# A change to a kernel

A Trainium2 kernel in Tile for eight cores. Each change is traced through the code before it is run; then its result is given, and at the end why.

## The inputs

From the reference program:

~~~python
kernel_name = 'mk_flamingo_gated_d1_seqx_r8_34ac9a'
~~~

The reference program's inputs, by name, type and shape, before any split over the cores:

~~~text
x: bfloat16 [16, 128, 256]
ctx_2048: bfloat16 [16, 128, 256]
g_xattn: bfloat16 [1]
g_ffn: bfloat16 [1]
L0_xattn_ssm_kernel: bfloat16 [16, 256]
L0_xattn_D: bfloat16 [16]
L0_ffn_w_norm: bfloat16 [256]
L0_ffn_w_router: bfloat16 [256, 32]
L0_ffn_w_gate: bfloat16 [32, 256, 176]
L0_ffn_w_up: bfloat16 [32, 256, 176]
L0_ffn_w_down: bfloat16 [32, 176, 256]
L0_ffn_sw_gate: bfloat16 [256, 704]
L0_ffn_sw_up: bfloat16 [256, 704]
L0_ffn_sw_down: bfloat16 [704, 256]
L0_ffn_w_shared_gate: bfloat16 [256, 1]
~~~

## The kernel

This version passes the check below.

~~~python
from concourse import mybir, bass
from concourse.masks import make_identity
BF = mybir.dt.bfloat16
F32 = mybir.dt.float32
F16 = mybir.dt.float16
U16 = mybir.dt.uint16
U8 = mybir.dt.uint8
I32 = mybir.dt.int32
ALU = mybir.AluOpType
ACT = mybir.ActivationFunctionType
ALL = ("core_a", "core_b", "hbm")
FT = [(0, 128), (128, 128), (256, 128), (384, 128), (512, 128), (640, 64)]
def bc(a, dim, n):
    shp = list(a.shape)
    shp[dim] = n
    return a.broadcast_to(shp)
def input_shard_spec():
    return {
        "x": (None, ALL, None),
        "ctx_2048": (None, ALL, None),
        "L0_xattn_ssm_kernel": (ALL, None),
        "L0_xattn_D": (ALL,),
        "L0_ffn_w_gate": (ALL, None, None),
        "L0_ffn_w_up": (ALL, None, None),
        "L0_ffn_w_down": (ALL, None, None),
    }
def kernel(tc, ins, outs):
    nc = tc.nc
    out = outs[0]
    G = [list(range(8))]
    pid = nc.partition_id()
    def kernel(sb, cp, psum_mm, psum_tr, psum_acc, every, mall, yall, fin):
        v, s, g, te, sy = nc.vector, nc.scalar, nc.gpsimd, nc.tensor, nc.sync
        def T(shape, dt=BF, name=None, pool=sb):
            return pool.tile(shape, dt, name=name)
        def mm(name="mm"):
            return psum_mm.tile([128, 512], F32, name=name, tag="mm")
        def tr(shape, dt, name="tr"):
            return psum_tr.tile(shape, dt, name=name, tag="tr")
        def acc(name="acc"):
            return psum_acc.tile([128, 512], F32, name=name, tag="acc")
        rows = lambda a, t: a[:, :, :].rearrange("b r l -> (b r) l")[t * 128:(t + 1) * 128, :]
        rows2 = lambda a: a[:, :, :].rearrange("b r l -> (b r) l").rearrange("(t p) l -> p t l", t=2)
        kp = nc.dram_tensor("kp", [2, 384], BF)
        ka = kp.ap()
        ctx_sb = T([128, 2, 256], name="ctx_sb")
        x_sb = T([128, 2, 256], name="x_sb")
        wz = T([128, 512], name="wz")
        Dsb = T([128, 2], name="Dsb")
        gg = T([128, 2], name="gg")
        Tk = T([128, 2, 256], name="Tk")
        wr = T([128, 2, 33], name="wr")
        wn = T([128, 2], name="wn")
        swg = T([128, 2, 704], name="swg")
        swu = T([128, 2, 704], name="swu")
        swd = T([128, 6, 256], name="swd")
        wg = T([128, 4, 2, 176], name="wg")
        wu = T([128, 4, 2, 176], name="wu")
        wd = T([88, 4, 2, 256], name="wd")
        dum = T([128, 2], F32, name="dum")
        sy.dma_start(out=ctx_sb[:], in_=rows2(ins["ctx_2048"]))
        s.dma_start(out=ka[:, 128:384], in_=ins["L0_xattn_ssm_kernel"][:, :])
        zer = T([2, 128], name="zer")
        v.memset(zer[:], 0.0)
        sy.dma_start(out=x_sb[:], in_=rows2(ins["x"]))
        sy.dma_start(out=ka[:, 0:128], in_=zer[:])
        sy.dma_start(out=Dsb[:], in_=bc(ins["L0_xattn_D"][:].unsqueeze(0), 0, 128))
        sy.dma_start(out=gg[:, 0:1], in_=bc(ins["g_xattn"][:].unsqueeze(0), 0, 128))
        sy.dma_start(out=gg[:, 1:2], in_=bc(ins["g_ffn"][:].unsqueeze(0), 0, 128))
        sy.dma_start(out=Tk[:], in_=bass.AP(tensor=ka.tensor, offset=ka.offset + 1, ap=[[1, 128], [384, 2], [1, 256]]))
        sy.dma_start(out=wr[:, :, 0:32], in_=ins["L0_ffn_w_router"][:, :].rearrange("(k p) e -> p k e", k=2))
        sy.dma_start(out=wr[:, :, 32:33], in_=ins["L0_ffn_w_shared_gate"][:, :].rearrange("(k p) e -> p k e", k=2))
        sy.dma_start(out=wn[:], in_=ins["L0_ffn_w_norm"][:].rearrange("(k p) -> p k", k=2))
        sy.dma_start(out=swg[:], in_=ins["L0_ffn_sw_gate"][:, :].rearrange("(k p) f -> p k f", k=2))
        sy.dma_start(out=swu[:], in_=ins["L0_ffn_sw_up"][:, :].rearrange("(k p) f -> p k f", k=2))
        sd = ins["L0_ffn_sw_down"]
        sy.dma_start(out=swd[:, 0:5, :], in_=sd[0:640, :].rearrange("(k p) d -> p k d", k=5))
        sy.dma_start(out=swd[0:64, 5, :], in_=sd[640:704, :])
        sy.dma_start(out=wg[:], in_=ins["L0_ffn_w_gate"][:, :, :].rearrange("e (k p) f -> p e k f", k=2))
        sy.dma_start(out=wu[:], in_=ins["L0_ffn_w_up"][:, :, :].rearrange("e (k p) f -> p e k f", k=2))
        sy.dma_start(out=wd[:], in_=ins["L0_ffn_w_down"][:, :, :].rearrange("e (k p) d -> p e k d", k=2))
        v.memset(dum[:], 0.0)
        v.memset(wz[:], 0.0)
        s.activation(dum[:], dum[:], ACT.Tanh)
        ident = T([128, 128], name="ident")
        make_identity(nc, ident[:])
        id32 = T([128, 128], F32, name="id32")
        id16 = T([128, 128], F16, name="id16")
        mhalf = T([128, 2], F32, name="mhalf")
        ones = T([128, 128], name="ones")
        TR = T([128, 128], name="TR")
        Z = T([128, 240], name="Z")
        anti = T([128, 128], name="anti")
        av32 = T([128, 128], F32, name="av32")
        sel = lambda o, i, pat, base, cm: g.affine_select(out=o, in_=i, pattern=pat, compare_op=ALU.is_ge, fill=0.0, base=base, channel_multiplier=cm)
        v.memset(ones[:], 1.0)
        v.memset(av32[:], 1.0 / 256)
        v.memset(anti[:], 0.0)
        v.memset(mhalf[:], -0.5)
        v.tensor_copy(id32[:], ident[:])
        v.tensor_copy(id16[:], ident[:])
        g.affine_select(out=anti[:], in_=anti[:], compare_op=ALU.not_equal, fill=1.0, base=-127, pattern=[[1, 128]], channel_multiplier=1)
        iota16 = T([128, 128, 14], name="iota16")
        g.iota(iota16[:], pattern=[[1, 128], [0, 14]], base=1, channel_multiplier=0, allow_small_or_imprecise_dtypes=True)
        iop = T([128, 1], F32, name="iop")
        g.iota(iop[:], pattern=[[0, 1]], base=1, channel_multiplier=1, allow_small_or_imprecise_dtypes=True)
        rst = T([128, 4, 16], name="rst")
        v.memset(rst[:], 1.0)
        v.memset(rst[:, :, 0:1], 0.0)
        v.memset(Z[:, 0:112], 0.0)
        v.memset(Z[:, 128:240], 1.0)
        def warm(n):
            w = mm("wps")
            for i in range(n):
                te.matmul(w[:], wz[:, 0:128], wz[:], start=True, stop=True)
        warm(4)
        tg = T([128, 2], F32, name="tg")
        crev = T([128, 2, 256], name="crev")
        ca = T([128, 2, 256], name="ca")
        cb = T([128, 2, 256], name="cb")
        kab = [[T([128, 2, 16, 16], name=f"k{w}_{t}") for t in range(2)] for w in range(3)]
        kT2, ka2, kb2 = kab
        for t in range(2):
            c0 = ctx_sb[:, t, 127:128]
            rv = bass.AP(tensor=c0.tensor, offset=c0.offset, ap=[list(c0.ap[0]), [128, 2], [-1, 128]])
            v.tensor_copy(crev[:, t].rearrange("p (a c) -> p a c", a=2), rv)
        v.tensor_scalar(ca[:].bitcast(U16), crev[:].bitcast(U16), 0xFFE0, None, ALU.bitwise_and)
        v.tensor_tensor(cb[:], crev[:], ca[:], ALU.subtract)
        for n, (t, w) in enumerate(((0, 0), (0, 1), (0, 2), (1, 0), (1, 2), (1, 1))):
            pool_, tag_ = ((psum_tr, "tr"), (psum_tr, "tr"), (psum_acc, "acc"), (psum_acc, "acc"), (psum_mm, "mm"), (psum_mm, "mm"))[n]
            pk = pool_.tile([128, 256], BF, name="kT", tag=tag_)
            for lb in range(2):
                te.transpose(pk[:, lb * 128:(lb + 1) * 128], (crev, ca, cb)[w][:, t, lb * 128:(lb + 1) * 128], ident[:])
            src = bc(pk[:].rearrange("p (b j) -> p b j", j=8).unsqueeze(2), 2, 2)
            s.activation(kab[w][t][:].rearrange("p l b (u j) -> p (l b) u j", u=2), src, ACT.Copy, scale=0.25)
            if n == 2:
                s.activation(tg[:], gg[:], ACT.Tanh)
        warm(7)
        st = T([128, 2, 6], F32, name="st")
        mv = T([128, 2, 2], F32, name="mv")
        rt = T([128, 2], F32, name="rt")
        AD = T([128, 2, 128], F16, name="AD")
        for t in range(2):
            v.bn_stats(st[:, t, :], x_sb[:, t, :])
        for t in range(2):
            v.bn_aggr(mv[:, t, :], st[:, t, :])
        v.tensor_scalar(rt[:], mv[:, :, 1], 1e-5, None, ALU.add)
        g.tensor_scalar(AD[:, 0, :], anti[:], Dsb[:, 0:1], None, ALU.mult)
        g.tensor_tensor(rt[:], rt[:], mhalf[:], ALU.pow)
        g.tensor_scalar(AD[:, 1, :], anti[:], Dsb[:, 1:2], None, ALU.mult)
        kv = [[[T([128, 16, 8, 8], F16, name=f"kv{t}{lb}{w}") for w in range(2)] for lb in range(2)] for t in range(2)]
        def mkkv(eng, t, lb, w):
            in0 = bc(kT2[t][:, lb, :, 0:8].unsqueeze(2), 2, 8)
            b0 = (ka2, kb2)[w][t][:, lb, :, 0:8]
            in1 = bass.AP(tensor=b0.tensor, offset=b0.offset, ap=[list(b0.ap[0]), [16, 16], [1, 8], [1, 8]])
            eng.tensor_tensor(kv[t][lb][w][:], in0, in1, ALU.mult)
        TA = T([128, 2, 128], F16, name="TA")
        q = [T([128, 256], F32, name=f"q{t}") for t in range(2)]
        qT2 = [T([128, 2, 16, 16], F32, name=f"qT2_{t}") for t in range(2)]
        pq = [None, None]
        def mkqn(t):
            s.activation(q[t][:], x_sb[:, t, :], ACT.Identity, scale=rt[:, t:t + 1], bias=qb[:, t:t + 1])
        def mkq(t):
            pq[t] = tr([128, 256], F32, "qT")
            for lb in range(2):
                te.transpose(pq[t][:, lb * 128:(lb + 1) * 128], q[t][:, lb * 128:(lb + 1) * 128], id32[:])
            src = bc(pq[t][:].rearrange("p (b j) -> p b j", j=8).unsqueeze(2), 2, 2)
            s.copy(qT2[t][:].rearrange("p l b (u j) -> p (l b) u j", u=2), src)
        qb = T([128, 2], F32, name="qb")
        wnf = T([128, 2], F32, name="wnf")
        mkkv(v, 0, 0, 0)
        mkkv(v, 0, 0, 1)
        v.tensor_scalar(rt[:], rt[:], tg[:, 0:1], 16.0, ALU.mult, ALU.mult)
        v.scalar_tensor_tensor(qb[:], mv[:, :, 0], -1.0, rt[:], ALU.mult, ALU.mult)
        v.tensor_tensor(TA[:], Tk[:, :, 0:128], AD[:], ALU.add)
        mkqn(0)
        mkkv(g, 1, 0, 1)
        mkkv(g, 1, 1, 1)
        mkkv(v, 0, 1, 0)
        mkkv(v, 0, 1, 1)
        mkkv(v, 1, 0, 0)
        v.tensor_scalar(wnf[:], wn[:], (1 + 1e-6) ** -0.5, None, ALU.mult)
        x1T = [acc(f"x1T{t}") for t in range(2)]
        prod = [[T([128, 8, 128], F32, name=f"prod{t}{lo}") for lo in range(2)] for t in range(2)]
        pad = [[T([128, 4, 128], F32, name=f"pad{t}{lo}") for lo in range(2)] for t in range(2)]
        Cs = {}
        def cmm(t, lo, h):
            Cs[t, lo, h] = C = mm("C")
            kvh = lambda lb, w: kv[t][lb][w][:].rearrange("p (b h) d j -> p b h (d j)", h=2)[:, :, h, :]
            Cv = C[:].rearrange("p (b c) -> p b c", b=8)
            terms = [(TA[:, h, :], lo, w) for w in range(2)]
            if lo == 1:
                terms = [(Tk[:, h, 128:256], 0, w) for w in range(2)] + terms
            for i, (st_, lb, w) in enumerate(terms):
                te.matmul(Cv, st_, kvh(lb, w), start=(i == 0), stop=(i == len(terms) - 1))
        def cprod(t, lo, h):
            C = Cs[t, lo, h]
            b0 = qT2[t][:, lo, h, 0:8]
            qv = bass.AP(tensor=b0.tensor, offset=b0.offset, ap=[list(b0.ap[0]), [32, 8], [1, 8], [1, 8]])
            pv = prod[t][lo][:].rearrange("p d (b h j) -> p b h d j", b=8, h=2)[:, :, h]
            v.tensor_tensor(pv, C[:].rearrange("p (b d j) -> p b d j", b=8, d=8), qv, ALU.mult)
        def conv(t, lo, h):
            cmm(t, lo, h)
            cprod(t, lo, h)
        def fold(eng, t, lo, h):
            hv = lambda a: a.rearrange("p d (b h j) -> p d b h j", b=8, h=2)[:, :, :, h]
            eng.tensor_tensor(hv(pad[t][lo][:]), hv(prod[t][lo][:, 0:4]), hv(prod[t][lo][:, 4:8]), ALU.add)
        def fold2(eng, t, lo):
            eng.tensor_tensor(pad[t][lo][:, 0:2], pad[t][lo][:, 0:2], pad[t][lo][:, 2:4], ALU.add)
        def dsum(t, lo):
            if (t, lo) in ((0, 0), (1, 1)):
                for k in range(2):
                    te.matmul(x1T[t][:, k * 128:(k + 1) * 128], x_sb[:, t, k * 128:(k + 1) * 128], ident[:], start=(k == 0), stop=False)
            nd = 4 if (t, lo) == (0, 1) else 2
            for d in range(nd):
                te.matmul(x1T[t][:, lo * 128:(lo + 1) * 128], id32[:], pad[t][lo][:, d, :], start=False, stop=(d == nd - 1 and lo != t))
        wr32 = T([128, 2, 33], F32, name="wr32")
        wrc = T([128, 2, 33], F32, name="wrc")
        cmm(0, 0, 0)
        mkq(0)
        mkqn(1)
        cmm(0, 0, 1)
        cprod(0, 0, 0)
        fold(g, 0, 0, 0)
        cprod(0, 0, 1)
        fold(g, 0, 0, 1)
        fold2(g, 0, 0)
        for k in range(2):
            s.activation(wr32[:, k, :], wr[:, k, :], ACT.Copy, scale=wnf[:, k:k + 1])
        mkkv(v, 1, 1, 0)
        cmm(0, 1, 0)
        cmm(0, 1, 1)
        mkq(1)
        cprod(0, 1, 0)
        fold(g, 0, 1, 0)
        cprod(0, 1, 1)
        fold(g, 0, 1, 1)
        conv(1, 0, 0)
        fold(g, 1, 0, 0)
        conv(1, 0, 1)
        fold(g, 1, 0, 1)
        fold2(g, 1, 0)
        conv(1, 1, 0)
        conv(1, 1, 1)
        fold(v, 1, 1, 0)
        fold(v, 1, 1, 1)
        fold2(v, 1, 1)
        dsum(0, 0)
        dsum(0, 1)
        wm = tr([128, 512], F32, "wm")
        for k in range(2):
            te.matmul(wm[:, 0:33], av32[:], wr32[:, k, :], start=(k == 0), stop=(k == 1))
        v.tensor_tensor(wrc[:], wr32[:], bc(wm[:, 0:33].unsqueeze(1), 1, 2), ALU.subtract)
        sel(TR[:], ones[:], [[1, 128]], 0, -1)
        v.tensor_copy(Z[:, 112:128], TR[:, bass.ds(pid * 16, 16)])
        x1s = [T([128, 256], F32, name=f"x1s{t}") for t in range(2)]
        xT = [T([128, 256], F32, name=f"xT{t}") for t in range(2)]
        lg = [None, None]
        st2 = T([128, 2, 6], F32, name="st2")
        mv2 = T([128, 2, 2], F32, name="mv2")
        rr = [T([128, 1], F32, name=f"rr{t}") for t in range(2)]
        xh = [T([128, 256], F16, name=f"xh{t}") for t in range(2)]
        m8 = [T([128, 8], F32, name=f"m8_{t}") for t in range(2)]
        nm = [T([128, 1], F32, name=f"nm{t}") for t in range(2)]
        mask = [T([128, 32], name=f"mask{t}") for t in range(2)]
        rp = T([128, 2, 32], F32, name="rp")
        lgs = [T([128, 1], F32, name=f"lgs{t}") for t in range(2)]
        x1 = [None, None]
        def xback(t):
            x1[t] = mm("x1")
            for k in range(2):
                te.transpose(x1[t][:, k * 128:(k + 1) * 128], xT[t][:, k * 128:(k + 1) * 128], id32[:])
        def logits(t):
            lg[t] = tr([128, 512], F32, "lg")
            for k in range(2):
                te.matmul(lg[t][:, 0:33], xT[t][:, k * 128:(k + 1) * 128], wrc[:, k, :], start=(k == 0), stop=(k == 1))
        def stats(t):
            v.bn_stats(st2[:, t, :], x1[t][:, 0:256])
            v.bn_aggr(mv2[:, t, :], st2[:, t, :])
            v.tensor_scalar(rr[t][:], mv2[:, t, 1:2], 1e-11 / (1 + 1e-6), None, ALU.add)
            g.tensor_tensor(rr[t][:], rr[t][:], mhalf[:, 0:1], ALU.pow)
        def bcast(dst, src, sem):
            inc = cp.remote_dma_broadcast_einops(dst[:], src[:], remote_sem=cp.sems[sem], repeat="R (b r) l -> S (R r) b l", sizes={"b": 8, "r": 16})
            cp.wait_inc(cp.sems[sem], inc, acquire=[dst[:]])
        def topk(t):
            l32 = lg[t][:, 0:32]
            v.max(m8[t][:], l32)
            v.memset(m8[t][:, 4:8], 3.0e38)
            v.match_replace(rp[:, t, :], m8[t][:], l32, 3.2e38)
            v.tensor_scalar(mask[t][:], rp[:, t, :], 3.1e38, None, ALU.is_ge)
        nb = T([128, 1], F32, name="nb")
        def norm(t):
            if t == 0:
                v.tensor_scalar(xh[t][:], x1[t][:, 0:256], mv2[:, t, 0:1], rr[t][:, 0:1], ALU.subtract, ALU.mult)
                return
            s.activation(xh[t][:], x1[t][:, 0:256], ACT.Identity, scale=rr[t][:, 0:1], bias=nb[:, 0:1])
        def negmax(t):
            v.tensor_scalar(nm[t][:], m8[t][:, 0:1], rr[t][:, 0:1], -1.0, ALU.mult, ALU.mult)
        ex = T([128, 2, 32], F32, name="ex")
        es = T([128, 2], F32, name="es")
        gs = T([128, 2], F32, name="gs")
        px = [None, None]
        xnT = [T([128, 2, 128], F16, name=f"xnT{t}") for t in range(2)]
        def expo(t):
            s.activation(ex[:, t, :], lg[t][:, 0:32], ACT.Exp, scale=rr[t][:, 0:1], bias=nm[t][:, 0:1], accum_out=es[:, t:t + 1])
            s.copy(lgs[t][:], lg[t][:, 32:33])
        def xntr(t):
            px[t] = psum_mm.tile([128, 2, 128], F16, name="xnTp", tag="mm")
            for k in range(2):
                te.transpose(px[t][:, k, :], xh[t][:, k * 128:(k + 1) * 128], id16[:])
        hs = [[T([128, 2, 128], name=f"hs{t}{fp}") for fp in range(3)] for t in range(2)]
        gu = {}
        def up(t, fp):
            gu[t, fp] = G_ = mm("gu")
            for i in range(2):
                f0, fs = FT[fp * 2 + i]
                for w, wt_ in enumerate((swg, swu)):
                    o = (w * 2 + i) * 128
                    for k in range(2):
                        te.matmul(G_[0:fs, o:o + 128], wt_[:, k, f0:f0 + fs], xnT[t][:, k, :], start=(k == 0), stop=(k == 1))
        def act(t, fp):
            G_ = gu[t, fp]
            sg = sb.tile([128, 256], BF, name="sg", tag="sg", bufs=3)
            hv = hs[t][fp][:].rearrange("p i c -> p (i c)")
            for r0, r1, c1 in ([(0, 128, 256)] if fp < 2 else [(0, 64, 256), (64, 128, 128)]):
                s.activation(sg[r0:r1, 0:c1], G_[r0:r1, 0:c1], ACT.Silu)
            for r0, r1, c1 in ([(0, 128, 256)] if fp < 2 else [(0, 64, 256), (64, 128, 128)]):
                v.tensor_tensor(hv[r0:r1, 0:c1], G_[r0:r1, 256:256 + c1], sg[r0:r1, 0:c1], ALU.mult)
        s.copy(xT[0][:], x1T[0][:, 0:256])
        dsum(1, 1)
        dsum(1, 0)
        s.copy(xT[1][:], x1T[1][:, 0:256])
        logits(0)
        xback(0)
        logits(1)
        xback(1)
        v.max(m8[0][:], lg[0][:, 0:32])
        v.memset(m8[0][:, 4:8], 3.0e38)
        v.bn_stats(st2[:, 0, :], x1[0][:, 0:256])
        v.match_replace(rp[:, 0, :], m8[0][:], lg[0][:, 0:32], 3.2e38)
        v.bn_aggr(mv2[:, 0, :], st2[:, 0, :])
        v.tensor_scalar(mask[0][:], rp[:, 0, :], 3.1e38, None, ALU.is_ge)
        v.tensor_scalar(rr[0][:], mv2[:, 0, 1:2], 1e-11 / (1 + 1e-6), None, ALU.add)
        g.tensor_tensor(rr[0][:], rr[0][:], mhalf[:, 0:1], ALU.pow)
        bcast(mall[0], mask[0], 0)
        topk(1)
        bcast(mall[1], mask[1], 1)
        s.copy(x1s[0][:], x1[0][:, 0:256])
        warm(5)
        norm(0)
        bcast(every[0], xh[0], 2)
        stats(1)
        g.tensor_scalar(nb[:], mv2[:, 1, 0:1], rr[1][:, 0:1], -1.0, ALU.mult, ALU.mult)
        negmax(0)
        expo(0)
        norm(1)
        bcast(every[1], xh[1], 3)
        s.copy(x1s[1][:], x1[1][:, 0:256])
        M2 = T([128, 4, 16], name="M2")
        I2 = T([128, 4, 16], name="I2")
        for t in range(2):
            v.tensor_copy(M2[:, :, t * 8:(t + 1) * 8], mall[t][:, :, bass.ds(pid * 4, 4)].rearrange("p b e -> p e b"))
        fl = lambda a: a[:].rearrange("p a b -> p (a b)")
        v.tensor_tensor_scan(fl(I2), fl(rst), fl(M2), 0.0, ALU.mult, ALU.add)
        negmax(1)
        expo(1)
        pw = T([128, 2, 4, 8, 2], name="pw")
        po = acc("po")
        for t in range(2):
            for b in range(8):
                te.matmul(po[:, t * 32:t * 32 + 32], Z[:, 112 - 16 * b:240 - 16 * b], mall[t][:, b, :], start=(t == 0 and b == 0), stop=False)
        for b in range(8):
            te.matmul(po[:, 32:64], ones[:], mall[0][:, b, :], start=False, stop=(b == 7))
        pp = acc("pp")
        pos = pp[:, 0:64].rearrange("p (e b) -> p e b", b=16)
        te.matmul(pos, TR[:], M2[:], start=True, stop=False)
        te.matmul(pos[:, :, 1:16], ones[:], I2[:, :, 0:15], start=False, stop=True)
        posx = T([128, 16, 4], name="posx")
        v.scalar_tensor_tensor(posx[:].rearrange("p b e -> p e b"), pos, 200.0, M2[:], ALU.min, ALU.mult)
        xntr(0)
        for k in range(2):
            s.activation(xnT[0][:, k, :], px[0][:, k, :], ACT.Copy, scale=wnf[:, k:k + 1])
        up(0, 0)
        xntr(1)
        for k in range(2):
            s.activation(xnT[1][:, k, :], px[1][:, k, :], ACT.Copy, scale=wnf[:, k:k + 1])
        Pt = {}
        xe_ps = [None, None]
        xeT = [[T([128, 2, 128], F16, name=f"xeT{ep}{k}") for k in range(2)] for ep in range(2)]
        def mkP(ep, b0, b1):
            Pt[ep, b0] = P = T([128, 128, b1 - b0, 2], name=f"P{ep}_{b0}")
            in0 = bc(posx[:, b0:b1, ep * 2:ep * 2 + 2].unsqueeze(1), 1, 128)
            v.tensor_tensor(P[:], in0, iota16[:].rearrange("p s (a e) -> p s a e", e=2)[:, :, 0:b1 - b0, :], ALU.is_equal)
            for b in range(b0, b1):
                Pt[ep, b] = P[:, :, b - b0, :]
        def gather(ep, b0, b1):
            if b0 == 0:
                xe_ps[ep] = mm(f"xe{ep}")
            for b in range(b0, b1):
                for k in range(2):
                    te.matmul(xe_ps[ep][:, k * 256:(k + 1) * 256].rearrange("p (s e) -> p s e", e=2), every[b // 8][:, b % 8, k * 128:(k + 1) * 128], Pt[ep, b], start=(b == 0 and k == 0), stop=(b == 12 and k == 1))
        def rest():
            with tc.If(need < 128):
                for ep in range(2):
                    mkP(ep, 13, 16)
                for ep in range(2):
                    gather(ep, 13, 16)
        def xevac(ep):
            s.activation(xeT[ep][0][:], xe_ps[ep][:, 0:256].rearrange("p (s e) -> p e s", e=2), ACT.Copy, scale=wnf[:, 0:1])
            v.tensor_scalar(xeT[ep][1][:], xe_ps[ep][:, 256:512].rearrange("p (s e) -> p e s", e=2), wnf[:, 1:2], None, ALU.mult)
        re_ = lambda a: a.rearrange("p (R e) -> p R e", e=4)
        for t in range(2):
            v.scalar_tensor_tensor(pw[:, 0, :, :, t].rearrange("p e R -> p R e"), re_(po[:, t * 32:t * 32 + 32]), 200.0, re_(mask[t][:]), ALU.min, ALU.mult)
        mkP(0, 0, 4)
        v.reciprocal(es[:], es[:])
        for t in range(2):
            v.tensor_scalar(pw[:, 1, :, :, t].rearrange("p e R -> p R e"), ex[:, t, :].rearrange("p (R e) -> p R e", e=4), es[:, t:t + 1], tg[:, 1:2], ALU.mult, ALU.mult)
        cnt = T([128, 1], I32, name="cnt")
        v.tensor_reduce(cnt[96:128, :], pos[96:128, :, 12], axis=mybir.AxisListType.X, op=ALU.min)
        up(0, 1)
        pT_ps = tr([128, 128], BF, "pT")
        te.transpose(pT_ps[:], pw[:].rearrange("p i e R t -> p (i e R t)"), ident[:])
        pT8 = T([64, 128], U8, name="pT8")
        wT = T([128, 128], name="wT")
        s.copy(pT8[:], pT_ps[0:64, :])
        s.copy(wT[64:128, :], pT_ps[64:128, :])
        pd = nc.dram_tensor("pd", [64, 128], U8)
        wdr = nc.dram_tensor("wdr", [64, 128], BF)
        pda, wda = pd.ap(), wdr.ap()
        sy.dma_start(out=pda[:, :], in_=pT8[:])
        s.dma_start(out=wda[:, :], in_=wT[64:128, :])
        s.activation(dum[:], dum[:], ACT.Silu)
        pB, wB = [None] * 4, [None] * 4
        def rowload(dst, a, e):
            w = dst is wB
            dst[e] = sb.tile([128, 8, 2, 128], BF if w else U8, name="wB" if w else "pB", tag="wB" if w else "pB", bufs=3)
            sy.dma_start(out=dst[e][:].rearrange("p R t k -> p (R t k)"), in_=bass.AP(tensor=a.tensor, offset=a.offset + e * 2048, ap=[[0, 128], [1, 2048]]))
        for dst, a, e in ((pB, pda, 0), (pB, pda, 3), (wB, wda, 0), (wB, wda, 3), (pB, pda, 1), (wB, wda, 1)):
            rowload(dst, a, e)
        mkP(0, 4, 9)
        mkP(0, 9, 13)
        mkP(1, 0, 1)
        gather(0, 0, 12)
        gather(1, 0, 1)
        need = nc.values_load(cnt[127:128, 0:1], engines=[mybir.EngineType.PE, mybir.EngineType.DVE])
        rest()
        act(0, 0)
        gather(0, 12, 13)
        xevac(0)
        mkP(1, 1, 7)
        act(0, 1)
        up(0, 2)
        mkP(1, 7, 13)
        r1 = T([128, 2], F32, name="r1")
        b1 = T([128, 2], F32, name="b1")
        b2 = T([128, 2], F32, name="b2")
        gl = T([128, 2], F32, name="gl")
        base = [T([128, 256], F32, name=f"base{t}") for t in range(2)]
        g.tensor_scalar(r1[:], mv2[:, :, 1], 1e-5, None, ALU.add)
        g.tensor_tensor(r1[:], r1[:], mhalf[:], ALU.pow)
        g.tensor_scalar(b1[:], r1[:], tg[:, 1:2], None, ALU.mult)
        g.tensor_tensor(b2[:], b1[:], mv2[:, :, 0], ALU.mult)
        g.tensor_scalar(b2[:], b2[:], -1.0, None, ALU.mult)
        g.tensor_scalar(b1[:], b1[:], 1.0, None, ALU.add)
        for t in range(2):
            g.tensor_scalar(gl[:, t:t + 1], lgs[t][:], rr[t][:, 0:1], None, ALU.mult)
        s.activation(gs[:], gl[:], ACT.Tanh, scale=0.5)
        g.tensor_scalar(gs[:], gs[:], 0.5, 0.5, ALU.mult, ALU.add)
        g.tensor_scalar(gs[:], gs[:], tg[:, 1:2], None, ALU.mult)
        y = [T([128, 256], name=f"y{e}") for e in range(4)]
        incy = [None] * 4
        gue = [None] * 4
        he = [None] * 4
        shp = [acc(f"shp{t}") for t in range(2)]
        def sdown(t):
            for fi, (f0, fs) in enumerate(FT):
                te.matmul(shp[t][:, 0:256], hs[t][fi // 2][0:fs, fi % 2, :], swd[0:fs, fi, :], start=(fi == 0), stop=(fi == 5))
        def addbase(t):
            v.scalar_tensor_tensor(base[t][:], shp[t][:, 0:256], gs[:, t:t + 1], base[t][:], ALU.mult, ALU.add)
        def eup(e):
            gue[e] = mm("gue")
            for w, wt_ in enumerate((wg, wu)):
                for ft in range(2):
                    for k in range(2):
                        o = (w * 2 + ft) * 128
                        te.matmul(gue[e][0:88, o:o + 128], wt_[:, e, k, ft * 88:(ft + 1) * 88], xeT[e // 2][k][:, e % 2, :], start=(k == 0), stop=(k == 1))
        def eact(e):
            sge = sb.tile([88, 256], BF, name="sge", tag="sge", bufs=2)
            he[e] = sb.tile([88, 256], BF, name="he", tag="he", bufs=2)
            s.activation(sge[:], gue[e][0:88, 0:256], ACT.Silu)
            v.tensor_tensor(he[e][:], gue[e][0:88, 256:512], sge[:], ALU.mult)
        def edown(e):
            yp = mm("yp")
            for ft in range(2):
                te.matmul(yp[:, 0:256], he[e][:, ft * 128:(ft + 1) * 128], wd[:, e, ft, :], start=(ft == 0), stop=(ft == 1))
            s.copy(y[e][:], yp[:, 0:256])
            incy[e] = cp.remote_dma_broadcast_einops(yall[e][:], y[e][:], remote_sem=cp.sems[4 + e], repeat="R p f -> S p R f")
            cp.wait_inc(cp.sems[4 + e], incy[e], acquire=[yall[e][:]])
        PT = [T([128, 8, 2, 128], name=f"PT{e}") for e in range(4)]
        def mkPT(e, part=0):
            if e < 3:
                v.scalar_tensor_tensor(PT[e][:], pB[e][:], iop[:, 0:1], wB[e][:], ALU.is_equal, ALU.mult)
            elif part == 0:
                g.tensor_scalar(PT[e][:], pB[e][:], iop[:, 0:1], None, ALU.is_equal)
            else:
                g.tensor_tensor(PT[e][:], PT[e][:], wB[e][:], ALU.mult)
        def combine(e, t):
            for R in range(8):
                te.matmul(op[t][:, 0:256], PT[e][:, R, t, :], yall[e][:, R, :], start=(e == 0 and R == 0), stop=(e == 3 and R == 7))
        def finish(t):
            res = T([128, 256], name=f"res{t}")
            v.tensor_tensor(res[:], op[t][:, 0:256], base[t][:], ALU.add)
            incf = cp.remote_dma_broadcast_einops(fin[t][:], res[:], remote_sem=cp.sems[8 + t], repeat="R (b r) l -> S (R r) b l", sizes={"b": 8, "r": 16})
            cp.wait_inc(cp.sems[8 + t], incf, acquire=[fin[t][:]])
            sy.dma_start(out=out[t * 8:(t + 1) * 8, :, :].rearrange("b p l -> p b l"), in_=fin[t][:])
        eup(0)
        eact(0)
        act(0, 2)
        gather(1, 1, 7)
        up(1, 0)
        eup(1)
        eact(1)
        act(1, 0)
        mkPT(0)
        rowload(pB, pda, 2)
        rowload(wB, wda, 2)
        gather(1, 7, 13)
        up(1, 1)
        mkPT(3, 0)
        edown(0)
        edown(1)
        mkPT(3, 1)
        xevac(1)
        act(1, 1)
        up(1, 2)
        mkPT(1)
        eup(2)
        eact(2)
        eup(3)
        eact(3)
        act(1, 2)
        mkPT(2)
        sdown(0)
        op = [tr([128, 512], F32, f"op{t}") for t in range(2)]
        combine(0, 0)
        edown(2)
        edown(3)
        for t in range(2):
            s.activation(base[t][:], x1s[t][:], ACT.Identity, scale=b1[:, t:t + 1], bias=b2[:, t:t + 1])
        addbase(0)
        combine(0, 1)
        combine(1, 0)
        combine(1, 1)
        sdown(1)
        addbase(1)
        combine(2, 0)
        combine(3, 0)
        finish(0)
        combine(2, 1)
        combine(3, 1)
        finish(1)
    with tc.sbuf_pool(name="sb", bufs=1) as sb, tc.psum_pool(name="pmm", bufs=4) as psum_mm, tc.psum_pool(name="ptr", bufs=2) as psum_tr, tc.psum_pool(name="pacc", bufs=2) as psum_acc:
        every = [sb.tile([128, 8, 256], F16, name=f"every{t}") for t in range(2)]
        mall = [sb.tile([128, 8, 32], BF, name=f"mall{t}") for t in range(2)]
        yall = [sb.tile([128, 8, 256], BF, name=f"yall{e}") for e in range(4)]
        fin = [sb.tile([128, 8, 256], BF, name=f"fin{t}") for t in range(2)]
        with tc.collective(replica_groups=G, shared_outs=[a[:] for a in every + mall + yall + fin], sems=10) as cp:
            with tc.manual_schedule():
                kernel(sb, cp, psum_mm, psum_tr, psum_acc, every, mall, yall, fin)
~~~

## The check

Each version is built for the chip and then run in the instruction-level simulator with its race detector on. The run must end, and the outputs must be finite and agree with the reference within bounds. A version can fail by a data race, a semaphore race, a deadlock, NaN or inf, wrong values, a read of memory that it has not written, or a refusal by the build. The simulator fills memory that was never written with NaN and refuses most reads of bytes that still belong to an earlier tile. Tile gives a tile its slot at its first write; tiles of one tag take their slots in the order in which the code first writes them, while other ready work may be reordered; a deadlock over slots is found when the kernel is built. The race detector takes semaphore waits and drains, with what follows from them, as order. Queue order serves between TensorE's matmuls and transposes, except in the row-tile case below; on another engine it does not order a compute instruction's write after an earlier compute instruction's read, whatever the distance. It also counts as data races, when nothing orders them, two engines on one PSUM bank and 32-partition quadrant, reads included; two matmuls from different row tiles of one tiling mode into one bank and quadrant; and two Pool instructions in which different Q7 cores both read or both write the same 16 partitions, the cores being counted from each operand's start partition. A wait on an engine's compute instruction covers its earlier compute instructions. Most reads of SBUF or PSUM bytes last written under another tensor's name are refused, padding included.

## Change 1, to the kernel above

~~~diff
--- before.py
+++ after.py
@@ -303,7 +303,6 @@
         xnT = [T([128, 2, 128], F16, name=f"xnT{t}") for t in range(2)]
         def expo(t):
             s.activation(ex[:, t, :], lg[t][:, 0:32], ACT.Exp, scale=rr[t][:, 0:1], bias=nm[t][:, 0:1], accum_out=es[:, t:t + 1])
-            s.copy(lgs[t][:], lg[t][:, 32:33])
         def xntr(t):
             px[t] = psum_mm.tile([128, 2, 128], F16, name="xnTp", tag="mm")
             for k in range(2):
@@ -352,10 +351,6 @@
         stats(1)
         g.tensor_scalar(nb[:], mv2[:, 1, 0:1], rr[1][:, 0:1], -1.0, ALU.mult, ALU.mult)
         negmax(0)
-        expo(0)
-        norm(1)
-        bcast(every[1], xh[1], 3)
-        s.copy(x1s[1][:], x1[1][:, 0:256])
         M2 = T([128, 4, 16], name="M2")
         I2 = T([128, 4, 16], name="I2")
         for t in range(2):
@@ -363,27 +358,29 @@
         fl = lambda a: a[:].rearrange("p a b -> p (a b)")
         v.tensor_tensor_scan(fl(I2), fl(rst), fl(M2), 0.0, ALU.mult, ALU.add)
         negmax(1)
-        expo(1)
         pw = T([128, 2, 4, 8, 2], name="pw")
         po = acc("po")
-        for t in range(2):
+        def pomm(t):
             for b in range(8):
                 te.matmul(po[:, t * 32:t * 32 + 32], Z[:, 112 - 16 * b:240 - 16 * b], mall[t][:, b, :], start=(t == 0 and b == 0), stop=False)
+        pomm(0)
+        xntr(0)
+        for k in range(2):
+            s.activation(xnT[0][:, k, :], px[0][:, k, :], ACT.Copy, scale=wnf[:, k:k + 1])
+        expo(0)
+        expo(1)
+        norm(1)
+        bcast(every[1], xh[1], 3)
+        pomm(1)
         for b in range(8):
             te.matmul(po[:, 32:64], ones[:], mall[0][:, b, :], start=False, stop=(b == 7))
+        up(0, 0)
         pp = acc("pp")
         pos = pp[:, 0:64].rearrange("p (e b) -> p e b", b=16)
         te.matmul(pos, TR[:], M2[:], start=True, stop=False)
         te.matmul(pos[:, :, 1:16], ones[:], I2[:, :, 0:15], start=False, stop=True)
         posx = T([128, 16, 4], name="posx")
         v.scalar_tensor_tensor(posx[:].rearrange("p b e -> p e b"), pos, 200.0, M2[:], ALU.min, ALU.mult)
-        xntr(0)
-        for k in range(2):
-            s.activation(xnT[0][:, k, :], px[0][:, k, :], ACT.Copy, scale=wnf[:, k:k + 1])
-        up(0, 0)
-        xntr(1)
-        for k in range(2):
-            s.activation(xnT[1][:, k, :], px[1][:, k, :], ACT.Copy, scale=wnf[:, k:k + 1])
         Pt = {}
         xe_ps = [None, None]
         xeT = [[T([128, 2, 128], F16, name=f"xeT{ep}{k}") for k in range(2)] for ep in range(2)]
@@ -412,14 +409,21 @@
         for t in range(2):
             v.scalar_tensor_tensor(pw[:, 0, :, :, t].rearrange("p e R -> p R e"), re_(po[:, t * 32:t * 32 + 32]), 200.0, re_(mask[t][:]), ALU.min, ALU.mult)
         mkP(0, 0, 4)
+        warm(4)
+        gather(0, 0, 4)
+        xntr(1)
+        for k in range(2):
+            s.activation(xnT[1][:, k, :], px[1][:, k, :], ACT.Copy, scale=wnf[:, k:k + 1])
+        for t in range(2):
+            s.copy(lgs[t][:], lg[t][:, 32:33])
         v.reciprocal(es[:], es[:])
         for t in range(2):
             v.tensor_scalar(pw[:, 1, :, :, t].rearrange("p e R -> p R e"), ex[:, t, :].rearrange("p (R e) -> p R e", e=4), es[:, t:t + 1], tg[:, 1:2], ALU.mult, ALU.mult)
         cnt = T([128, 1], I32, name="cnt")
         v.tensor_reduce(cnt[96:128, :], pos[96:128, :, 12], axis=mybir.AxisListType.X, op=ALU.min)
-        up(0, 1)
         pT_ps = tr([128, 128], BF, "pT")
         te.transpose(pT_ps[:], pw[:].rearrange("p i e R t -> p (i e R t)"), ident[:])
+        up(0, 1)
         pT8 = T([64, 128], U8, name="pT8")
         wT = T([128, 128], name="wT")
         s.copy(pT8[:], pT_ps[0:64, :])
@@ -429,6 +433,7 @@
         pda, wda = pd.ap(), wdr.ap()
         sy.dma_start(out=pda[:, :], in_=pT8[:])
         s.dma_start(out=wda[:, :], in_=wT[64:128, :])
+        s.copy(x1s[1][:], x1[1][:, 0:256])
         s.activation(dum[:], dum[:], ACT.Silu)
         pB, wB = [None] * 4, [None] * 4
         def rowload(dst, a, e):
@@ -440,7 +445,7 @@
         mkP(0, 4, 9)
         mkP(0, 9, 13)
         mkP(1, 0, 1)
-        gather(0, 0, 12)
+        gather(0, 4, 12)
         gather(1, 0, 1)
         need = nc.values_load(cnt[127:128, 0:1], engines=[mybir.EngineType.PE, mybir.EngineType.DVE])
         rest()
~~~

### Trace

1. Hunks in diff order.
- `expo` loses its `lgs` copy (`lg`, tag "tr").
- `expo(0)`, `norm(1)`, `bcast(every[1], xh[1], 3)` and the `x1s[1]` copy leave their old place (tag "mm", sem 3).
- `expo(1)` moves. The `po` loop becomes `pomm(t)`. `xntr(0)` and its evacuations come between `pomm(0)` and `pomm(1)`, followed by both `expo` calls, `norm(1)` and sem 3's broadcast. `up(0, 0)` moves before `pp`. `xntr(1)` leaves this place.
- After `mkP(0, 0, 4)`: `warm(4)`, `gather(0, 0, 4)`, `xntr(1)` with its copies, and the `lgs` copies.
- `up(0, 1)` goes behind the `pT` transpose.
- The `x1s[1]` copy goes behind the `wda` DMA.
- `gather(0, 0, 12)` becomes `gather(0, 4, 12)`.

2. Slots of tag "mm", 4 buffers a, b, c, d. First writes run `x1[0]` a, `x1[1]` b, `wps` c, `px[0]` d, `gu[0,0]`, `wps`, `xe0`, `px[1]`, `gu[0,1]`, `xe1`. Does `x1[1]`, now held much longer, exhaust the pool?
- `gu[0,0]`: a is free, since `norm(0)`, the statistics and the `x1s[0]` copy are earlier.
- second `wps`: c is free, and d too after the `xnT[0]` copies.
- `xe0` takes d, or whichever of c and d is left. `px[1]` takes the slot of the finished `wps`. Live: `x1[1]`, `gu[0,0]`, `xe0`, `px[1]`, four.
- `gu[0,1]` takes `px[1]`'s slot, since both `xnT[1]` copies are written before it.
- `xe1` takes b, because `s.copy(x1s[1][:], x1[1][:, 0:256])` stands before `gather(1, 0, 1)`.
The count is exactly four.

3. Would strict rotation break this? It would hand the second `wps` slot b, while b's last read comes later. Strict rotation in the starting code would give `xe1` slot a, held by `gu[0,0]`, whose `act(0, 0)` is written after `gather(1, 0, 1)`. The starting code builds, so slots come from the free ones, and step 2 stands.

4. Tag "tr", 2 buffers: `lg[0]`, `lg[1]`, then `pT`. The last readers are now the late `lgs` copies. They precede `te.transpose(pT_ps[:], ...)` in the code and depend on nothing from `pT`. On ACT they sit behind the `xnT[1]` copies, which need `xntr(1)`, earlier on PE. No cycle arises.

5. Is there a wait cycle across PE, ACT and DVE?
- PE: `pomm(0)` (mall[0]), `xntr(0)`, `pomm(1)`, `up(0, 0)`, `pp`, `warm(4)`, `gather(0, 0, 4)`, `xntr(1)`, `pT`, `up(0, 1)`.
- ACT: `xnT[0]`, `expo(0)`, `expo(1)`, `norm(1)`, `xnT[1]`, `lgs`, `pT8`, `wT`, `x1s[1]`.
- DVE: `M2`, scan, `negmax(1)`, `posx`, `pw[:, 0]`, `mkP(0, 0, 4)`, reciprocal, `pw[:, 1]`.
`gather(0, 0, 4)` needs `mkP`, which needs `pp`, already issued. `pT` needs `pw`, which needs `es` from `expo`, early on ACT. `xe1` waits for `x1s[1]`, which follows `pT8`, which follows `pT`; all three are ahead of it. Closed.

6. Cross-core order: sem 3's broadcast now depends on `mall[0]` having arrived, through `pomm(0)`, and on `mall[1]`, through `negmax(1)` behind the `M2` copies. Each core sends sems 0, 1 and 2 before that, and none of those needs `every[1]`. The order 0, 1, 2, 3 is kept, with one increment and one wait per semaphore. Closed by `bcast(mall[0], mask[0], 0)` and `bcast(mall[1], mask[1], 1)` both standing before sem 3's broadcast.

7. Accumulation in `po`: only `t == 0 and b == 0` starts. The interposed transposes, which clear bits, write `px[0]`, a different bank. The Trainium skill's PSUM page limits a clear to the bank written, so the `pomm(1)` columns add onto or overwrite correctly. The closing `ones` loop still follows.

8. Accumulation in `xe0`: the first trip b=0, k=0 clears the bank; b=0, k=1 finds clear bits and overwrites; b=3 adds. `gather(0, 4, 12)` has `b0 == 4`, so no new tile is made; b=4 through 11 continue, and 12 still stops. Blocks 0..11 occur once each. The early part reads only `every[0]` and `Pt[0, 0..3]`, both written. `every[1]` is first read at b=8, after its acquire.

9. Data before use: `expo(1)` reads `nm[1]` from the earlier `negmax(1)`; `norm(1)` reads `nb` and `rr[1]`, also earlier. `up(0, 0)` and `up(0, 1)` use only `xnT[0]`; `up(1, ...)` comes far later. `lgs` and `x1s[1]` are first read in `gl` and `base`, later. Names resolve: `gather` and `mkP` are defined above their calls. Operand kinds are unchanged.

10. Bank conflicts: the late ACT reads of `lg` and `x1[1]` come after the DVE readers `topk(1)` and `stats(1)`, and the scheduler puts waits between two engines on one bank. The reuse of b by `xe1` waits for the ACT copy.

11. Forecast: no fault found. The riskiest access is `xe1` taking the slot of the long-lived `x1[1]`; it is closed by the `x1s[1]` copy standing before `gather(1, 0, 1)`. The leftover risk is the exact four-slot fit.

Verdict before the run: it passes the check (chance of passing: 87 in 100).

### Result

The version passed the check.

## Why change 1 passed

A near version deadlocked:

~~~text
concourse.bass_interp.DeadlockException: Deadlock detected!
Tile pT_548 (needed by I-549, InstMatmult from kernel.py::423) is waiting for a slot of tag 'tr' of pool 'ptr' (bufs=2); all of that tag's slots are held by lg_416, lg_422.
If the tiles on a line above must be live at the same time, raise bufs= for their tag or give some of them another tag.
Core 0, ins I-551, InstMatmult from kernel.py::319 deadlocked waiting for instruction I-549, InstMatmult from kernel.py::423 to start in instruction I-551
Core 0, ins I-552, InstMatmult from kernel.py::319 deadlocked waiting for instruction I-551, InstMatmult from kernel.py::319 to start in instruction I-552
[cut]
~~~

From that version to this one:

~~~diff
--- before.py
+++ after.py
@@ -415,4 +415,6 @@
         for k in range(2):
             s.activation(xnT[1][:, k, :], px[1][:, k, :], ACT.Copy, scale=wnf[:, k:k + 1])
+        for t in range(2):
+            s.copy(lgs[t][:], lg[t][:, 32:33])
         v.reciprocal(es[:], es[:])
         for t in range(2):
@@ -432,6 +434,4 @@
         sy.dma_start(out=pda[:, :], in_=pT8[:])
         s.dma_start(out=wda[:, :], in_=wT[64:128, :])
-        for t in range(2):
-            s.copy(lgs[t][:], lg[t][:, 32:33])
         s.copy(x1s[1][:], x1[1][:, 0:256])
         s.activation(dum[:], dum[:], ACT.Silu)
~~~

The place that could break most easily is tag "tr". `lg[0]` and `lg[1]` fill both slots of the pool opened with `bufs=2`, and `pT` needs one of them. The last reads of `lg` are `s.copy(lgs[t][:], lg[t][:, 32:33])`, which the change takes out of `expo`. In this version they stand before `te.transpose(pT_ps[:], ...)`, and what they wait for is earlier in the code, so a slot is freed for `pT`'s first write.

The near version differs only in having those copies after `s.dma_start(out=wda[:, :], in_=wT[64:128, :])`, hence behind the `pT8` and `wT` copies that read `pT`. There `pT` waits for a slot of `lg`, the `lg` slots for the late copies, and the copies, in ACT order, for `pT`.

The message shows the first of these waits: `pT_548`, needed by I-549, waits while "all of that tag's slots are held by lg_416, lg_422". I-551 and I-552 queue behind I-549; they are likely matmuls of `up(0, 1)`. The deciding rule comes from the check's text and the message: a tile gets its slot at its first write, and a deadlock over slots is found at build.

The long-lived `x1[1]` in tag "mm" also fits: its copy to `x1s[1]` stands before `gather(1, 0, 1)`, which first writes `xe1`.

On a chip. No chip run of this version is shown, and a pass in the simulator leaves that open.

The trace in hindsight. The forecast was right. Step 4 decided it: it places the `lgs` copies before the `pT` transpose, and the near version's message confirms that they may not stand behind the `pT8` and `wT` copies that read `pT`. Step 11 names `xe1` as the riskiest access, while the near run broke at `pT`.

Step 6 is false in "one increment and one wait per semaphore": eight senders add 2 each, 16 in all, and `cp.wait_inc` only declares that count. Its conclusion holds.

Step 9 is false in "use only `xnT[0]`": `up` also reads `swg` and `swu`, loaded at the start.

Step 10 names the DVE readers as "`topk(1)` and `stats(1)`"; `lg[0]` is read on DVE by the separate `v.max` and `v.match_replace` lines, also earlier.

The pass settles step 11's leftover risk, the fit in four "mm" slots in the build.

To carry over. When a change delays the last read of a PSUM tile in a pool whose slots are all taken, and `tc.manual_schedule()` fixes the order on the engines, check that this read stands before the next tile of that tag is first written, and not behind instructions on its engine that need that next tile.
